# A change to a kernel

A Trainium2 kernel in Tile for eight cores. Each change is traced through the code before it is run; then its result is given, and at the end why.

## The inputs

From the reference program:

~~~python
kernel_name = 'mk_macaron_d1_jaxref_r8_9f22a4'
_drawn_inputs = setup_float32
def setup_float32(seed: int=0):
    np.random.seed(seed)
    _w = jnp.asarray
    def _L0_attn_setup():
        import jax, jax.numpy as jnp
        import numpy as np
        N_HEAD = 32
        ROPE_BASE = 10000.0
        def _rope_cos_sin(T, n_elem, dtype):
            theta = 1.0 / ROPE_BASE ** (jnp.arange(0, n_elem, 2, dtype=dtype) / n_elem)
            seq_idx = jnp.arange(T, dtype=dtype)
            idx_theta = jnp.outer(seq_idx, theta)
            idx_theta2 = jnp.concatenate([idx_theta, idx_theta], axis=-1)
            return (jnp.cos(idx_theta2), jnp.sin(idx_theta2))
        def _apply_rope(x, cos, sin):
            d2 = x.shape[-1] // 2
            rot = jnp.concatenate([-x[..., d2:], x[..., :d2]], axis=-1)
            return x * cos + rot * sin
        key = jax.random.key(0)
        k1, k2, k3, k4 = jax.random.split(key, 4)
        B, T, C = (1, 256, 512)
        s_in = 1.0 / np.sqrt(C)
        return {'x': jax.random.normal(k1, (B, T, C), jnp.float32), 'w_attn': jax.random.normal(k2, (3 * C, C), jnp.float32) * s_in, 'w_proj': jax.random.normal(k3, (C, C), jnp.float32) * s_in, 'adapter_wte': jax.random.normal(k4, (10, C), jnp.float32), 'gating': jnp.ones((1,), jnp.float32)}
    _L0_attn_in = _L0_attn_setup()
    def _L0_ffn_setup():
        import jax, jax.numpy as jnp
        import numpy as np
        HIDDEN = 512
        INTER = 1376
        def _ternary_quantize(w):
            scale = jnp.mean(jnp.abs(w))
            return jnp.clip(jnp.round(w / scale), -1.0, 1.0) * scale
        key = jax.random.key(0)
        kx, kg, ku, kd = jax.random.split(key, 4)
        x = jax.random.normal(kx, (2, 256, HIDDEN), dtype=jnp.float32)
        w_gate = _ternary_quantize(jax.random.normal(kg, (INTER, HIDDEN), dtype=jnp.float32) * 0.02)
        w_up = _ternary_quantize(jax.random.normal(ku, (INTER, HIDDEN), dtype=jnp.float32) * 0.02)
        w_down = _ternary_quantize(jax.random.normal(kd, (HIDDEN, INTER), dtype=jnp.float32) * 0.02)
        return {'x': x, 'w_gate': w_gate, 'w_up': w_up, 'w_down': w_down}
    _L0_ffn_in = _L0_ffn_setup()
    _d = {'L0_attn_x': _L0_attn_in['x'], 'L0_attn_w_attn': _L0_attn_in['w_attn'], 'L0_attn_w_proj': _L0_attn_in['w_proj'], 'L0_attn_adapter_wte': _L0_attn_in['adapter_wte'], 'L0_attn_gating': _L0_attn_in['gating'], 'L0_ffn_w_gate': _L0_ffn_in['w_gate'], 'L0_ffn_w_up': _L0_ffn_in['w_up'], 'L0_ffn_w_down': _L0_ffn_in['w_down']}
    _x0 = _d['L0_attn_x']
    _d['L0_attn_x'] = jax.random.normal(jax.random.fold_in(jax.random.key(0), 1), (4, 512, 512), dtype=_x0.dtype)
    del _x0
    return _d
def setup_float32(seed=0):
    import zlib
    import numpy as np
    out = dict(_drawn_inputs(seed))
    spreads = {}
    factors = {}
    for name, (base, spread) in spreads.items():
        noise = np.random.default_rng([zlib.crc32(name.encode()), seed]).standard_normal(out[name].shape)
        drawn = base * np.exp(spread * noise) if base else spread * noise
        out[name] = jnp.asarray(drawn.astype(out[name].dtype))
    for name, factor in factors.items():
        out[name] = (out[name] * factor).astype(out[name].dtype)
    return out
def setup_inputs():
    return {k: jnp.asarray(v).astype(jnp.bfloat16) for k, v in setup_float32(0).items()}
~~~

## The kernel

This version passes the check below.

~~~python
import numpy as np
import ml_dtypes
import concourse.bass as bass
import concourse.tile as tile
from concourse import mybir
from concourse.libnrt import (
    PhysicalAddress,
    get_dma_mask_from_physical,
    logical_to_physical_core_id,
)
BF = mybir.dt.bfloat16
F32 = mybir.dt.float32
I8 = mybir.dt.int8
ALU = mybir.AluOpType
AF = mybir.ActivationFunctionType
AX = mybir.AxisListType
LIMIT = 16.0 * 64.0**2
HF = 0.5 - 2.0**-17
I_TILES = [i * 128 for i in range(8)] + [992, 1120, 1248]
def input_shard_spec():
    return {"L0_attn_x": (("core_a", "core_b"), None, None)}
def _consts():
    ident = np.eye(128)
    r = np.arange(128)
    rot = r[:, None] == (r[None, :] ^ 8)
    mav = (r[:, None] // 16) == (r[None, :] // 16)
    tri = r[None, :] >= r[:, None]
    sel = np.zeros((128, 128))
    for a in range(10):
        sel[a, a::16] = 1
    par = np.stack([(r // 16) % 2 == 0, (r // 16) % 2 == 1], 1)
    ones = np.zeros((128, 2, 32))
    ones[:, 0, 0:16] = 1
    ones[:, 1, 16:32] = 1
    theta = 1.0 / 10000.0 ** (np.arange(0, 16, 2, dtype=np.float32) / np.float32(16))
    ang = np.outer(np.arange(512, dtype=np.float32), theta.astype(np.float32)).astype(np.float32)
    ang = np.concatenate([ang, ang], -1)
    cos, sin = np.cos(ang).T, np.sin(ang).T
    sgn = np.where(np.arange(16) < 8, -1.0, 1.0)[:, None]
    low = np.where(r[None, :] <= r[:, None], 3e38, -3e38)
    blk = r[:, None] // 16 == np.arange(32)[None, :]
    parts = [
        ident, rot, np.tile(cos, (8, 1)), np.tile(sin * sgn, (8, 1)), mav, tri, sel, par, ones.reshape(128, 64), low, blk
    ]
    names = ["ident", "rot", "cos", "sin", "mav", "tri", "sel", "par", "ones", "low", "blk"]
    offs, o = {}, 0
    for n, p in zip(names, parts):
        offs[n] = (o, o + p.shape[1])
        o += p.shape[1]
    return np.concatenate([p.astype(np.float32) for p in parts], 1).astype(ml_dtypes.bfloat16), offs
def kernel(tc, ins, outs):
    nc = tc.nc
    x, w_attn, w_proj = ins["L0_attn_x"], ins["L0_attn_w_attn"], ins["L0_attn_w_proj"]
    adapter, gating = ins["L0_attn_adapter_wte"], ins["L0_attn_gating"]
    w_gate, w_up, w_down = ins["L0_ffn_w_gate"], ins["L0_ffn_w_up"], ins["L0_ffn_w_down"]
    out = outs[0]
    cdata, coff = _consts()
    cdram = nc.inline_tensor(cdata, name="cdata")
    from contextlib import ExitStack
    with ExitStack() as es:
        P = es.enter_context(tc.sbuf_pool(name="persist", bufs=1))
        W = es.enter_context(tc.sbuf_pool(name="work", bufs=2))
        PR = es.enter_context(tc.sbuf_pool(name="probs", bufs=11))
        ordered = {
            mybir.EngineType.PE,
            mybir.EngineType.Activation,
            mybir.EngineType.DVE,
            mybir.EngineType.Pool,
            mybir.EngineType.SP,
        }
        pT = es.enter_context(tc.psum_pool(name="pT", bufs=2))
        pS = es.enter_context(tc.psum_pool(name="pS", bufs=2))
        pC = es.enter_context(tc.psum_pool(name="pC", bufs=2))
        def T(shape, dt=BF, name=None):
            return P.tile(shape, dt, name=name)
        xn_in = [T([128, 2, 4, 128], name=f"xn_in{p}") for p in range(2)]
        y_in = [T([128, 2, 2, 128], name=f"y_in{p}") for p in range(2)]
        every = [T([128, 8, 512], name=f"every{p}") for p in range(2)]
        part1 = ExitStack()
        part1.enter_context(tc.manual_schedule(engines=ordered))
        consts = T([128, cdata.shape[1]], name="consts")
        cid = coff["rot"][0]
        def C(n, rows=128):
            a, b = coff[n]
            return consts[0:rows, a:b]
        ident = C("ident")
        wrm = T([128, 512], name="wrm")
        nc.vector.memset(wrm[:], 0.0)
        neghalf = T([128, 1], F32, name="neghalf")
        nc.vector.memset(neghalf[:], -0.5)
        euler = T([128, 1], F32, name="euler")
        nc.vector.memset(euler[:], 2.718281828459045)
        onesf = T([128, 128], name="onesf")
        nc.vector.memset(onesf[:], 1.0)
        nhf = T([128, 1], F32, name="nhf")
        nc.vector.memset(nhf[:], -HF)
        dummy = T([1, 1], F32, name="dummy")
        ha = nc.scalar.partition_id() % 2
        xt = T([128, 2, 512], name="xt")
        for p in range(2):
            nc.scalar.dma_start(out=xt[:, p, :], in_=x[0, bass.ds(ha * 128 + p * 256, 128), :])
        nc.scalar.dma_start(out=consts[:, 0:cid], in_=cdram[:, 0:cid])
        nc.scalar.activation(out=dummy[:], in_=neghalf[0:1, :], func=AF.Silu)
        wgT = T([128, 4, 1376], name="wgT")
        wuT = T([128, 4, 1376], name="wuT")
        wdT = T([128, 11, 512], name="wdT")
        def load_gu(i0, i1):
            for w, t in ((w_gate, wgT), (w_up, wuT)):
                nc.sync.dma_start_transpose(out=t[:, :, i0:i1], in_=w[i0:i1, :])
        def load_d(a, n):
            i0 = I_TILES[a]
            nc.sync.dma_start_transpose(out=wdT[:, a : a + n, :], in_=w_down[:, i0 : i0 + n * 128])
        load_gu(0, 256)
        load_gu(256, 512)
        load_gu(512, 1024)
        load_d(0, 4)
        load_gu(1024, 1376)
        load_d(4, 4)
        load_d(8, 3)
        hs = nc.sync.partition_id() % 2
        waT = T([128, 3, 4, 256], name="waT")
        wvT = waT[:, 2]
        for w in (1, 0, 2):
            nc.sync.dma_start_transpose(out=waT[:, w], in_=w_attn[bass.ds(hs * 256 + w * 512, 256), :])
        nc.sync.dma_start(out=consts[:, cid:], in_=cdram[:, cid:])
        ad = T([10, 512], name="ad")
        nc.sync.dma_start(out=ad[:], in_=adapter[:, :])
        gt = T([128, 1], name="gt")
        nc.sync.dma_start(out=gt[:], in_=gating.rearrange("(a b) -> a b", a=1).broadcast_to([128, 1]))
        wp = T([128, 4, 512], name="wp")
        nc.sync.dma_start(out=wp[:], in_=w_proj.rearrange("(b p) c -> p b c", p=128))
        def layernorm_T(src, dst, src2=None):
            st = W.tile([128, 6], F32, name="st")
            mv = W.tile([128, 2], F32, name="mv")
            rs = W.tile([128, 1], F32, name="rs")
            xn = W.tile([128, 512], BF, name="xn")
            nc.vector.bn_stats(out=st[:], in_=src)
            nc.vector.bn_aggr(out=mv[:], in_=st[:])
            nc.vector.tensor_scalar(rs[:], mv[:, 1:2], 1e-5, None, op0=ALU.add)
            nc.gpsimd.tensor_tensor(out=rs[:], in0=rs[:], in1=neghalf[:], op=ALU.pow)
            yield
            nc.vector.tensor_scalar(xn[:], src if src2 is None else src2, mv[:, 0:1], rs[:], op0=ALU.subtract, op1=ALU.mult)
            ps = pT.tile([128, 4, 128], BF, name="ptx", tag="pT")
            for k in range(4):
                nc.tensor.transpose(ps[:, k, :], xn[:, k * 128 : k * 128 + 128], ident)
            yield
            nc.vector.tensor_copy(out=dst, in_=ps[:])
        def run(*gens):
            gens = list(gens)
            while gens:
                for g in list(gens):
                    if next(g, StopIteration) is StopIteration:
                        gens.remove(g)
        def ffn_mm(its, xnT, nt, pool, cols=None):
            ps = pool.tile([128, len(its), 2, nt], F32, name="gu", tag="pS" if pool is pS else "pT")
            for c in cols or (slice(0, nt),):
                for a, it in enumerate(its):
                    i0 = I_TILES[it]
                    for w, wt in enumerate((wgT, wuT)):
                        for k in range(4):
                            nc.tensor.matmul(
                                ps[:, a, w, c],
                                lhsT=wt[:, k, i0 : i0 + 128],
                                rhs=xnT(k, c),
                                start=k == 0,
                                stop=k == 3,
                            )
            return ps
        def ffn_act(ps, its, nt):
            q = len(its)
            shp = [128, q, nt]
            nm = f"{q * nt}"
            s = W.tile(shp, F32, name="silu", tag="silu" + nm)
            v = W.tile(shp, F32, name="vv", tag="vv" + nm)
            c = W.tile(shp, F32, name="clip", tag="clip" + nm)
            w8 = W.tile(shp, I8, name="w8", tag="w8" + nm)
            g, u = ps[:, :, 0, :], ps[:, :, 1, :]
            nc.scalar.activation(out=s[:], in_=g, func=AF.Silu, scale=1.0 / 128)
            nc.vector.tensor_tensor(out=v[:], in0=s[:], in1=u, op=ALU.mult)
            nc.vector.tensor_scalar(c[:], v[:], -HF, 0.0, op0=ALU.add, op1=ALU.max)
            nc.vector.scalar_tensor_tensor(out=w8[:], in0=v[:], scalar=HF, in1=c[:], op0=ALU.add, op1=ALU.min)
            return w8
        def ffn_body(groups, mm, nt, iq, down):
            w8s = []
            for i in range(len(groups) + 2):
                if i < len(groups):
                    w8s.append(ffn_act(mm(i), groups[i], nt))
                if 1 <= i <= len(groups):
                    its = groups[i - 1]
                    nc.scalar.mul(out=iq[:, its[0] : its[0] + len(its), :], in_=w8s[i - 1][:], mul=128.0)
                if i >= 2:
                    down(groups[i - 2])
                yield
        def ffn_out(ps, resid, dst, half=None, n=512):
            c = W.tile([128, n], F32, name="clip2", tag=f"clip2{n}")
            w8 = W.tile([128, n], I8, name="w82", tag=f"w82{n}")
            nc.scalar.activation(out=c[:], in_=ps, func=AF.Relu, bias=nhf[:], scale=1.0)
            nc.vector.scalar_tensor_tensor(out=w8[:], in0=ps, scalar=HF, in1=c[:], op0=ALU.add, op1=ALU.min)
            yield
            nc.vector.scalar_tensor_tensor(out=dst, in0=w8[:], scalar=0.5, in1=resid, op0=ALU.mult, op1=ALU.add)
            if half is not None:
                yield
                nc.scalar.mul(out=half, in_=w8[:], mul=0.5)
        IT_PAIRS = [[0, 1], [2, 3], [4, 5], [6, 7], [8, 9], [10]]
        warm = pS.tile([128, 512], F32, name="warm", tag="pS")
        for i in range(12):
            nc.tensor.matmul(warm[:], lhsT=wrm[:, 0:128], rhs=wrm[:], start=True, stop=True)
        xnT1 = T([128, 4, 2, 128], name="xnT1")
        run(*[layernorm_T(xt[:, p, :], xnT1[:, :, p, :]) for p in range(2)])
        nc.gpsimd.memset(every[0][:].bitcast(F32), 0.0)
        nc.gpsimd.memset(every[1][:].bitcast(F32), 0.0)
        vz = T([128, 4, 8, 96], name="vz")
        nc.gpsimd.memset(vz[:].bitcast(F32), 0.0)
        pa = [T([128, 32, 16], name=f"pa{p}") for p in range(2)]
        for p in range(2):
            nc.gpsimd.memset(pa[p][:].bitcast(F32), 0.0)
        nc.gpsimd.memset(wdT[0:32, 8, :], 0.0)
        iq1 = [T([128, 11, 128], name=f"iq1{t}") for t in range(2)]
        x1 = T([128, 2, 512], F32, name="x1")
        acc = [pC.tile([128, 512], F32, name=f"down{t}", tag="pC") for t in range(2)]
        w8s, pools = {}, [0]
        def M(t, i):
            pools[0] += 1
            pool = pS if pools[0] % 2 else pT
            w8s[t, i] = ffn_mm(IT_PAIRS[i], lambda k, c: xnT1[:, k, t, c], 128, pool)
        def A(t, i):
            w8s[t, i] = ffn_act(w8s[t, i], IT_PAIRS[i], 128)
        def U(t, i):
            M(t, i)
            A(t, i)
        def V(t, i):
            its = IT_PAIRS[i]
            nc.scalar.mul(out=iq1[t][:, its[0] : its[0] + len(its), :], in_=w8s.pop((t, i))[:], mul=128.0)
        def D(t, *pairs):
            for i in pairs:
                for it in IT_PAIRS[i]:
                    nc.tensor.matmul(
                        acc[t][:], lhsT=iq1[t][:, it, :], rhs=wdT[:, it, :], start=it == 0, stop=it == 10
                    )
        U(0, 0), U(0, 1), V(0, 0), U(1, 0), V(0, 1), U(1, 1), V(1, 0), U(0, 2), V(1, 1), U(0, 3), V(0, 2)
        D(0, 0, 1), U(1, 2), V(0, 3), U(0, 4), V(1, 2), U(0, 5), V(0, 4), U(1, 3), V(0, 5)
        D(0, 2, 3), U(1, 4), V(1, 3), D(0, 4, 5)
        def me(arm):
            lg = arm.logical
            base = lg - lg % 8
            phys = lambda r: logical_to_physical_core_id(base + r, arm.node_id_4, trn_type="TRN2")
            return lg % 8, phys
        def masks(ps, pds):
            taken, res = 0, []
            per = 16 // len(pds)
            for pd in pds:
                free = get_dma_mask_from_physical(ps, pd) & ~taken
                mine = [e for e in range(16) if free >> e & 1][:per]
                assert len(mine) == per, (ps, pd, free)
                m = sum(1 << e for e in mine)
                taken |= m
                res.append(m)
            return res
        def transfer(src, dst, pd, mask, sem):
            pa = PhysicalAddress.from_phys(pd)
            return bass.RemoteDMATransfer(
                dma_engine_mask=mask,
                srcs=[src],
                dsts=[bass.Dst(dst, rid=pa.rid, pnc=pa.pnc, write_sem=sem)],
            )
        def pair_send(parts, sem, acquire):
            for arm in tc.SwitchCoreId([mybir.EngineType.Pool], n=128):
                rank, phys = me(arm)
                h = rank % 2
                ps = phys(rank)
                members = [rank - h, rank - h + 1]
                ms = masks(ps, [phys(m) for m in members])
                trs = []
                for dh, (m, mask) in enumerate(zip(members, ms)):
                    src, dst = parts(h, dh)
                    trs.append(transfer(src, dst, phys(m), mask, sem.sem))
                cc.remote_dma_fused(trs)
            cc.wait_inc(sem, 16, acquire=[acquire])
        xnT2 = [T([128, 4, 128], name=f"xnT2{p}") for p in range(2)]
        wpT = T([128, 4, 512], name="wpT")
        def wp_T():
            for k2 in range(2):
                ps = pT.tile([128, 2, 4, 128], BF, name="ptw", tag="pT")
                for k in range(2):
                    for b in range(4):
                        kk = 2 * k2 + k
                        nc.tensor.transpose(ps[:, k, b, :], wp[:, b, kk * 128 : kk * 128 + 128], ident)
                nc.scalar.copy(out=wpT[:, 2 * k2 : 2 * k2 + 2, :], in_=ps[:].rearrange("p k b o -> p k (b o)"))
                yield
        def send_xn(p):
            pair_send(lambda h, dh: (xnT2[p][:], xn_in[p][:, h]), cc.sems[p], xn_in[p][:])
        half1 = T([128, 2, 512], name="half1")
        out0, out1 = (ffn_out(acc[p][:], xt[:, p, :], x1[:, p, :], half1[:, p, :] if p else None) for p in range(2))
        ln0, ln1 = (layernorm_T(x1[:, p, :], xnT2[p][:]) for p in range(2))
        adT = T([128, 4, 10], name="adT")
        akb = T([128, 2, 8, 16], name="akb")
        av = T([10, 256], name="av")
        avb = T([128, 2, 128], name="avb")
        def adapter_kv():
            ps = pT.tile([128, 4, 16], BF, name="ptad", tag="pT")
            for kc in range(4):
                nc.tensor.transpose(ps[:, kc, 0:10], ad[:, kc * 128 : kc * 128 + 128], ident[0:10, 0:10])
            nc.vector.tensor_copy(out=adT[:], in_=ps[:, :, 0:10])
            yield
            psk = pT.tile([128, 2, 10], F32, name="psk", tag="pT")
            for c in range(2):
                for kc in range(4):
                    nc.tensor.matmul(
                        psk[:, c, :],
                        lhsT=waT[:, 1, kc, c * 128 : c * 128 + 128],
                        rhs=adT[:, kc, :],
                        start=kc == 0,
                        stop=kc == 3,
                    )
            nc.vector.memset(akb[:], 0.0)
            for c in range(2):
                nc.vector.tensor_tensor(
                    out=akb[:, c, :, 0:10],
                    in0=psk[:, c, :].unsqueeze(1).broadcast_to([128, 8, 10]),
                    in1=C("mav").rearrange("p (h a) -> p h a", h=8)[:, :, 0:10],
                    op=ALU.mult,
                )
            yield
            psv = pT.tile([128, 256], F32, name="psv", tag="pT")
            for kc in range(4):
                nc.tensor.matmul(psv[0:10], lhsT=adT[:, kc, :], rhs=wvT[:, kc], start=kc == 0, stop=kc == 3)
            nc.vector.tensor_scalar(av[:], psv[0:10], gt[0:10], None, op0=ALU.mult)
            yield
            psv2 = pT.tile([128, 2, 128], F32, name="psv2", tag="pT")
            nc.tensor.matmul(psv2[:], lhsT=C("sel", 10), rhs=av[:], start=True, stop=True)
            nc.vector.tensor_tensor(
                out=avb[:], in0=psv2[:], in1=C("mav").unsqueeze(1).broadcast_to([128, 2, 128]), op=ALU.mult
            )
            yield
        q8 = T([128, 2, 512], name="q8")
        kz = T([128, 2, 2, 512], name="kz")
        parf = T([128, 2], F32, name="parf")
        sqs = T([128, 2, 2, 512], name="sqs")
        ones = C("ones").rearrange("p (a b) -> p a b", a=2)
        tri = C("tri")
        yT = [T([128, 2, 2, 128], name=f"yT{p}") for p in range(2)]
        paT = [T([128, 2, 256], name=f"paT{p}") for p in range(2)]
        def vproj(p):
            xi = xn_in[p]
            for b in range(2):
                ps = pT.tile([128, 8, 2, 16], F32, name="psv_", tag="pT")
                for kc in range(4):
                    nc.tensor.matmul(ps[:], lhsT=xi[:, b, kc, :], rhs=wvT[:, kc], start=kc == 0, stop=kc == 3)
                dst = vz[:, 2 * p + b].rearrange("p a (e y) -> p a e y", e=2)
                (nc.vector.tensor_copy if p else nc.scalar.copy)(out=dst[:, :, :, 0:16], in_=ps[:])
                yield
        def qk(p, w):
            xi = xn_in[p]
            tok = slice(p * 256, p * 256 + 256)
            ps = pT.tile([128, 2, 256], F32, name="psqk", tag="pT")
            for c in range(2):
                for kc in range(4):
                    nc.tensor.matmul(
                        ps[:, c, :],
                        lhsT=waT[:, w, kc, c * 128 : c * 128 + 128],
                        rhs=xi[:, :, kc, :],
                        start=kc == 0,
                        stop=kc == 3,
                    )
            raw = W.tile([128, 2, 256], BF, name="raw")
            nc.scalar.copy(out=raw[:], in_=ps[:])
            if p:
                nc.gpsimd.tensor_tensor(out=sqs[:, 1 - w, :, tok], in0=raw[:], in1=raw[:], op=ALU.mult)
            else:
                nc.scalar.activation(out=sqs[:, 1 - w, :, tok], in_=raw[:], func=AF.Square)
            yield
            ps2 = pT.tile([128, 2, 256], F32, name="psrot", tag="pT")
            nc.tensor.matmul(ps2[:], lhsT=C("rot"), rhs=raw[:], start=True, stop=True)
            t1 = W.tile([128, 2, 256], BF, name="t1")
            t2 = W.tile([128, 2, 256], BF, name="t2")
            cos, sin = (C(n)[:, tok].unsqueeze(1).broadcast_to([128, 2, 256]) for n in ("cos", "sin"))
            (nc.gpsimd if p or not w else nc.vector).tensor_tensor(out=t1[:], in0=raw[:], in1=cos, op=ALU.mult)
            nc.vector.tensor_tensor(out=t2[:], in0=ps2[:], in1=sin, op=ALU.mult)
            if w == 0:
                nc.vector.tensor_tensor(out=q8[:, :, tok], in0=t1[:], in1=t2[:], op=ALU.add)
            else:
                nc.vector.tensor_tensor(out=t1[:], in0=t1[:], in1=t2[:], op=ALU.add)
                nc.vector.tensor_scalar(kz[:, :, 0, tok], t1[:], C("par")[:, 0:1], None, op0=ALU.mult)
                if p:
                    nc.vector.tensor_scalar(kz[:, :, 1, tok], t1[:], C("par")[:, 1:2], None, op0=ALU.mult)
                else:
                    nc.scalar.activation(out=kz[:, :, 1, tok], in_=t1[:], func=AF.Copy, scale=parf[:, 1:2])
            yield
        def adapter_attn(p):
            ps = pT.tile([128, 2, 16, 16], F32, name="psas", tag="pT")
            for b in range(2):
                for c in range(2):
                    nc.tensor.matmul(
                        ps[:, b, 8 * c : 8 * c + 8, :],
                        lhsT=q8[:, c, (2 * p + b) * 128 : (2 * p + b + 1) * 128],
                        rhs=akb[:, c],
                        start=True,
                        stop=True,
                    )
            s = ps[:].rearrange("p b h a -> p (b h) a")[:, :, 0:10]
            mx = W.tile([128, 32], F32, name="amx")
            e = W.tile([128, 32, 10], F32, name="aexp")
            nc.vector.tensor_reduce(out=mx[:], in_=s, axis=AX.X, op=ALU.max)
            nc.vector.tensor_tensor(
                out=e[:], in0=s, in1=mx[:].unsqueeze(2).broadcast_to([128, 32, 10]), op=ALU.subtract
            )
            yield
            nc.scalar.activation(out=e[:], in_=e[:], func=AF.Exp, scale=512.0**-0.5)
            sm = W.tile([128, 32], F32, name="asum")
            yield
            nc.vector.tensor_reduce(out=sm[:], in_=e[:], axis=AX.X, op=ALU.add)
            nc.vector.reciprocal(out=sm[:], in_=sm[:])
            nc.vector.tensor_tensor(
                out=pa[p][:, :, 0:10], in0=e[:], in1=sm[:].unsqueeze(2).broadcast_to([128, 32, 10]), op=ALU.mult
            )
            yield
            pst = pT.tile([128, 2, 2, 128], BF, name="ptpa", tag="pT")
            for b in range(2):
                for c in range(2):
                    nc.tensor.transpose(
                        pst[:, c, b, :],
                        pa[p][:, b * 16 + c * 8 : b * 16 + c * 8 + 8, :].rearrange("p h a -> p (h a)"),
                        ident,
                    )
            nc.vector.tensor_copy(out=paT[p][:], in_=pst[:].rearrange("p c b q -> p c (b q)"))
            yield
        ssm = T([64, 2, 2], F32, name="ssm")
        flag = T([1, 1], mybir.dt.int32, name="flag")
        esc = T([128, 2], F32, name="esc")
        guard = {}
        def bounds(p):
            ps = pT.tile([64, 2, 256], F32, name="ssq", tag="pT")
            for w in range(2):
                for c in range(2):
                    nc.tensor.matmul(
                        ps[32 * c : 32 * c + 32, w, :],
                        lhsT=C("blk"),
                        rhs=sqs[:, w, c, p * 256 : p * 256 + 256],
                        start=True,
                        stop=True,
                        tile_position=(0, 32 * c),
                    )
            nc.vector.tensor_reduce(out=ssm[:, p, :], in_=ps[:], axis=AX.X, op=ALU.max)
        def decide(p):
            b2 = W.tile([64, 2], F32, name="b2")
            ok = W.tile([64, 1], BF, name="ok")
            if p:
                nc.vector.tensor_tensor(out=b2[:], in0=ssm[:, 0, :], in1=ssm[:, 1, :], op=ALU.max)
            bb = b2 if p else ssm[:, 0, :]
            nc.vector.tensor_scalar(ok[:], bb[:, 0:1], bb[:, 1:2], LIMIT, op0=ALU.mult, op1=ALU.is_le)
            ps = pT.tile([128, 1], F32, name="cnt", tag="pT")
            nc.tensor.matmul(ps[:], lhsT=onesf[0:64, :], rhs=ok[:], start=True, stop=True)
            nc.vector.tensor_scalar(esc[:, p : p + 1], ps[:], 63.5, 0.25, op0=ALU.is_gt, op1=ALU.mult)
            if p:
                nc.vector.tensor_scalar(flag[:], ps[0:1], 63.5, None, op0=ALU.is_lt)
        def load_flag():
            guard["rv"] = nc.values_load(
                flag[:],
                engines=(mybir.EngineType.Pool, mybir.EngineType.PE, mybir.EngineType.DVE),
                min_val=0,
                max_val=1,
                skip_runtime_bounds_check_because="a comparison",
            )
        def exact(p):
            with tc.If(guard["rv"] > 0):
                for b in range(2):
                    for c in range(2):
                        nk = (2 * p + b + 1) * 128
                        q0 = (2 * p + b) * 128
                        acc = pC.tile([128, 128], F32, name="accx", tag="pC")
                        for hd in range(8):
                            m, hi = hd // 2, hd % 2
                            rows = slice(32 * m, 32 * m + 32)
                            ps = pS.tile([128, 512], F32, name="sx", tag="pS")
                            nc.tensor.matmul(
                                ps[:, 0:nk],
                                lhsT=q8[rows, c, q0 : q0 + 128],
                                rhs=kz[rows, c, hi, 0:nk],
                                start=True,
                                stop=True,
                                tile_position=(32 * m, 0),
                            )
                            nc.vector.tensor_tensor(
                                out=ps[:, nk - 128 : nk], in0=ps[:, nk - 128 : nk], in1=C("low"), op=ALU.min
                            )
                            mx = W.tile([128, 1], F32, name="mxx")
                            z = W.tile([128, 1], F32, name="zx")
                            ex = W.tile([128, 512], F32, name="ex", tag="clip2512")
                            pr = W.tile([128, 512], BF, name="prx", tag="xn")
                            nc.vector.tensor_reduce(out=mx[:], in_=ps[:, 0:nk], axis=AX.X, op=ALU.max)
                            nc.vector.tensor_scalar(
                                ex[:, 0:nk], ps[:, 0:nk], mx[:], 0.25, op0=ALU.subtract, op1=ALU.mult
                            )
                            nc.gpsimd.tensor_tensor(
                                out=ex[:, 0:nk], in0=euler[:].broadcast_to([128, nk]), in1=ex[:, 0:nk], op=ALU.pow
                            )
                            nc.vector.tensor_reduce(out=z[:], in_=ex[:, 0:nk], axis=AX.X, op=ALU.add)
                            nc.vector.reciprocal(out=z[:], in_=z[:])
                            nc.vector.tensor_scalar(pr[:, 0:nk], ex[:, 0:nk], z[:], None, op0=ALU.mult)
                            pt = pT.tile([128, 4, 128], BF, name="ptxx", tag="pT")
                            for kb in range(nk // 128):
                                nc.tensor.transpose(pt[:, kb, :], pr[:, kb * 128 : kb * 128 + 128], ident)
                            prT = W.tile([128, 4, 128], BF, name="prT", tag="raw")
                            nc.vector.tensor_copy(out=prT[:, 0 : nk // 128], in_=pt[:, 0 : nk // 128])
                            for kb in range(nk // 128):
                                nc.tensor.matmul(
                                    acc[32 * m : 32 * m + 32, :],
                                    lhsT=vz[:, kb, 4 * c + m, 32 * hi : 32 * hi + 32],
                                    rhs=prT[:, kb, :],
                                    start=hi == 0 and kb == 0,
                                    stop=hi == 1 and kb == nk // 128 - 1,
                                    tile_position=(0, 32 * m),
                                    skip_group_check=True,
                                )
                        ax = W.tile([128, 128], F32, name="ax")
                        nc.vector.tensor_copy(out=ax[:], in_=acc[:])
                        ya = pT.tile([128, 128], F32, name="yax", tag="pT")
                        nc.tensor.matmul(
                            ya[:], lhsT=avb[:, c, :], rhs=paT[p][:, c, b * 128 : b * 128 + 128], start=True, stop=True
                        )
                        nc.vector.tensor_tensor(out=yT[p][:, b, c, :], in0=ax[:], in1=ya[:], op=ALU.add)
        def scores(p, c, u, un):
            e = u % 2
            tot = un[-1][3] + un[-1][2]
            ps = pS.tile([128, 2, 512], F32, name="sc", tag="pS")
            for kb, qs, n, off in un:
                for hi in range(2):
                    m = 2 * (u // 2) + hi
                    rows = slice(32 * m, 32 * m + 32)
                    nc.tensor.matmul(
                        ps[:, hi, off : off + n],
                        lhsT=kz[rows, c, e, kb * 128 : kb * 128 + 128],
                        rhs=q8[rows, c, 256 * p + qs : 256 * p + qs + n],
                        start=True,
                        stop=True,
                        tile_position=(32 * m, 0),
                    )
            pr = PR.tile([128, 2, 512], BF, name="pr")
            nc.scalar.activation(out=pr[:, :, 0:tot], in_=ps[:, :, 0:tot], func=AF.Exp, scale=esc[:, p : p + 1])
            if un[0][0] == 2 * p:
                d = pr[:].rearrange("p h (b x) -> p h b x", x=256)[:, :, :, 0:128]
                nc.vector.tensor_tensor(
                    out=d, in0=d, in1=tri.unsqueeze(1).unsqueeze(1).broadcast_to([128, 2, 2, 128]), op=ALU.mult
                )
            return pr
        def nosync(after, before):
            tc.add_manual_dep(
                after.ins,
                before.ins.name,
                mybir.DependencyInfo(mybir.DependencyClass.NoSync, mybir.DependencyReason.DATA),
                reason="accumulation start",
            )
        firsts = {}
        def pv(p, c, un, prs, nz):
            nkb = 2 * p + 2
            for kb, qs, n, off in un:
                for hi in range(2):
                    for z in range(2):
                        for m in range(4):
                            mm = nc.tensor.matmul(
                                nz[32 * m : 32 * m + 32, z, qs : qs + n],
                                lhsT=ones[:, hi, :] if z else vz[:, kb, 4 * c + m, 32 * hi : 32 * hi + 32],
                                rhs=prs[2 * (m // 2) + hi][:, m % 2, off : off + n],
                                start=kb == 0 and hi == 0 and z == 0,
                                stop=kb == nkb - 1 and hi == 1,
                                tile_position=(0, 32 * m),
                                skip_group_check=True,
                            )
                            if kb == 0 and hi == 0 and z == 0:
                                firsts[p, c, m] = mm
                            else:
                                nosync(mm, firsts[p, c, m])
        def norm(p, c, nz):
            ya = pT.tile([128, 256], F32, name="ya", tag="pT")
            nc.tensor.matmul(ya[:], lhsT=avb[:, c, :], rhs=paT[p][:, c, :], start=True, stop=True)
            rz = W.tile([128, 256], F32, name="rz")
            nc.scalar.activation(out=rz[:], in_=nz[:, 1, :], func=AF.Ln)
            last = nc.scalar.activation(out=rz[:], in_=rz[:], func=AF.Exp, scale=-1.0)
            nc.vector.tensor_tensor(out=rz[:], in0=nz[:, 0, :], in1=rz[:], op=ALU.mult)
            nc.vector.tensor_tensor(
                out=yT[p][:, :, c, :],
                in0=rz[:].rearrange("p (b q) -> p b q", b=2),
                in1=ya[:].rearrange("p (b q) -> p b q", b=2),
                op=ALU.add,
            )
            return last
        SHAPES = [
            [[(0, 0, 256, 0), (1, 128, 128, 256)]],
            [[(0, 0, 256, 0), (1, 0, 256, 256)], [(2, 0, 256, 0), (3, 128, 128, 256)]],
        ]
        batches = [(p, c, un) for p in range(2) for c in range(2) for un in SHAPES[p]]
        nzs = {}
        def attention(plan):
            def flush(late):
                (p, c, un), prs = late
                if un is SHAPES[p][0]:
                    nzs[p, c] = pC.tile([128, 2, 256], F32, name="nz", tag="pC")
                pv(p, c, un, prs, nzs[p, c])
            late = None
            for b, (p, c, un) in enumerate(batches):
                prs = []
                for m in range(4):
                    prs.append(scores(p, c, m, un))
                    if m == 1 and late:
                        flush(late)
                    for f in plan.pop((b, m), ()):
                        f()
                late = (p, c, un), prs
            flush(late)
            assert not plan, plan
        def send_y(p):
            pair_send(lambda h, dh: (yT[p][:, dh], y_in[p][:, h]), cc.sems[2 + p], y_in[p][:])
        x2 = T([128, 2, 512], F32, name="x2")
        fin = T([128, 2, 512], name="fin")
        xnT3 = [T([128, 4, 128], name=f"xnT3{p}") for p in range(2)]
        def proj(p, pj, start):
            for kc in range(4):
                nc.tensor.matmul(
                    pj[:],
                    lhsT=y_in[p][:, kc // 2, kc % 2, :],
                    rhs=wpT[:, kc, :],
                    start=start and kc == 0,
                    stop=kc == 3,
                )
        def proj_ln0():
            pj = pT.tile([128, 512], F32, name="pj", tag="pT")
            proj(0, pj, True)
            nc.vector.tensor_tensor(out=x2[:, 0, :], in0=pj[:], in1=x1[:, 0, :], op=ALU.add)
            yield from layernorm_T(x2[:, 0, :], xnT3[0][:])
        def proj_ln1():
            pj = pC.tile([128, 512], F32, name="pj", tag="pC")
            nc.tensor.matmul(pj[:], lhsT=ident, rhs=xt[:, 1, :], start=True, stop=False)
            nc.tensor.matmul(pj[:], lhsT=ident, rhs=half1[:, 1, :], start=False, stop=False)
            yield
            proj(1, pj, False)
            nc.scalar.copy(out=x2[:, 1, :], in_=pj[:])
            yield from layernorm_T(pj[:], xnT3[1][:], x2[:, 1, :])
        def ffn2(p):
            iq2 = W.tile([128, 11, 128], BF, name="iq2")
            ac = pC.tile([128, 512], F32, name="dn2", tag="pC")
            def down(its):
                for it in its:
                    nc.tensor.matmul(ac[:], lhsT=iq2[:, it, :], rhs=wdT[:, it, :], start=it == 0, stop=it == 10)
            yield from ffn_body(
                IT_PAIRS,
                lambda i: ffn_mm(IT_PAIRS[i], lambda k, c: xnT3[p][:, k, c], 128, pT if i % 2 else pS),
                128,
                iq2,
                down,
            )
            yield from ffn_out(ac[:], x2[:, p, :], fin[:, p, :])
        def gather(p):
            for arm in tc.SwitchCoreId([mybir.EngineType.Pool], n=128):
                rank, phys = me(arm)
                if rank != 0:
                    ps, pd = phys(rank), phys(0)
                    cc.remote_dma_fused(
                        [transfer(fin[:, p, :], every[p][:, rank], pd, get_dma_mask_from_physical(ps, pd), cc.sems[4 + p].sem)]
                    )
                else:
                    n_eng = sum(bin(get_dma_mask_from_physical(phys(r), phys(0))).count("1") for r in range(1, 8))
                    cc.wait_inc(cc.sems[4 + p], n_eng, acquire=[every[p][:]])
            nc.sync.dma_start(out=out[0, 256 * p : 256 * p + 128, :], in_=fin[:, p, :])
            for r in range(1, 8):
                t0 = 256 * p + (r % 2) * 128
                nc.sync.dma_start(out=out[r // 2, t0 : t0 + 128, :], in_=every[p][:, r, :])
        def chain(*gs):
            for g in gs:
                yield from g
        akv, a0, a1 = adapter_kv(), adapter_attn(0), adapter_attn(1)
        q0, q1, k0, k1, v0, v1 = qk(0, 0), qk(1, 0), qk(0, 1), qk(1, 1), vproj(0), vproj(1)
        l0, l1 = proj_ln0(), proj_ln1()
        def st(*gs):
            return [lambda g=g: next(g, None) for g in gs]
        def bd(p):
            return [lambda: bounds(p), lambda: decide(p)]
        def dense(n):
            ps = pS.tile([128, 512], F32, name="warm", tag="pS")
            for _ in range(n):
                nc.tensor.matmul(ps[:], lhsT=wrm[:, 0:128], rhs=wrm[:], start=True, stop=True)
        wpt = wp_T()
        next(out0)
        M(1, 5)
        D(1, 0, 1)
        V(1, 4)
        run(out0)
        next(ln0)
        cc = es.enter_context(
            tc.collective(
                replica_groups=[list(range(8))],
                shared_outs=[t[:] for t in (*xn_in, *y_in, *every)],
                sems=6,
            )
        )
        A(1, 5)
        D(1, 2, 3)
        V(1, 5)
        nc.scalar.preload_act_table_set("natural_log_exp_and_others")
        dense(3)
        next(ln0)
        run(ln0)
        send_xn(0)
        D(1, 4, 5)
        next(out1)
        next(out1)
        next(ln1)
        run(wpt)
        dense(2)
        nc.vector.tensor_copy(out=parf[:], in_=C("par"))
        next(k0)
        next(ln1)
        run(ln1)
        send_xn(1)
        next(q0)
        for f in st(k0, v0, q0) + [lambda: bounds(0)] + st(k1, akv, v0) + [lambda: decide(0)] + st(q1, akv, k1, q1):
            f()
        for f in st(akv, akv, akv):
            f()
        run(out0)
        run(out1)
        part1.close()
        plan = {
            (0, 0): bd(1),
            (0, 1): st(v1),
            (0, 2): st(v1),
            (0, 3): st(a0),
            (1, 0): st(a0),
            (1, 1): st(a0),
            (1, 2): st(a0),
            (1, 3): [load_flag],
            (2, 0): [lambda: norm(0, 0, nzs[0, 0])],
            (2, 2): [lambda: norm(0, 1, nzs[0, 1])],
            (3, 0): [lambda: exact(0), lambda: send_y(0)],
            (3, 1): st(a1),
            (3, 2): st(a1),
            (3, 3): st(a1),
            (4, 0): st(a1),
            (4, 2): [lambda: norm(1, 0, nzs[1, 0])],
            (4, 3): st(l0),
            (5, 0): st(l0),
            (5, 2): st(l0),
        }
        attention(plan)
        last_exp = norm(1, 1, nzs[1, 1])
        for g in (akv, a0, a1, q0, q1, k0, k1, v0, v1, l0, wpt):
            assert next(g, None) is None
        es.enter_context(tc.issue_after(last_exp.ins))
        nc.scalar.preload_act_table(AF.Silu)
        f0, f1 = ffn2(0), ffn2(1)
        next(f0)
        exact(1)
        send_y(1)
        next(l1)
        next(f0)
        next(f0)
        next(l1)
        next(f0)
        next(l1)
        next(f0)
        next(f0)
        run(l1)
        run(f0)
        gather(0)
        run(f1)
        gather(1)
~~~

## The check

Each version is built for the chip and then run in the instruction-level simulator with its race detector on. The run must end, and the outputs must be finite and agree with the reference within bounds. A version can fail by a data race, a semaphore race, a deadlock, NaN or inf, wrong values, a read of memory that it has not written, or a refusal by the build. The simulator fills memory that was never written with NaN and refuses most reads of bytes that still belong to an earlier tile. Tile gives a tile its slot at its first write; tiles of one tag take their slots in the order in which the code first writes them, while other ready work may be reordered; a deadlock over slots is found when the kernel is built.

## Change 1, to the kernel above

~~~diff
--- before.py
+++ after.py
@@ -60,7 +60,7 @@
     with ExitStack() as es:
         P = es.enter_context(tc.sbuf_pool(name="persist", bufs=1))
         W = es.enter_context(tc.sbuf_pool(name="work", bufs=2))
-        PR = es.enter_context(tc.sbuf_pool(name="probs", bufs=11))
+        PR = es.enter_context(tc.sbuf_pool(name="probs", bufs=8))
         ordered = {
             mybir.EngineType.PE,
             mybir.EngineType.Activation,
@@ -463,11 +463,12 @@
             )
         def exact(p):
             with tc.If(guard["rv"] > 0):
+                accs = pC.tile([128, 4, 128], F32, name="accx", tag="pC")
                 for b in range(2):
                     for c in range(2):
                         nk = (2 * p + b + 1) * 128
                         q0 = (2 * p + b) * 128
-                        acc = pC.tile([128, 128], F32, name="accx", tag="pC")
+                        acc = accs[:, 2 * b + c, :]
                         for hd in range(8):
                             m, hi = hd // 2, hd % 2
                             rows = slice(32 * m, 32 * m + 32)
@@ -513,19 +514,19 @@
                                     skip_group_check=True,
                                 )
                         ax = W.tile([128, 128], F32, name="ax")
-                        nc.vector.tensor_copy(out=ax[:], in_=acc[:])
+                        nc.vector.tensor_copy(out=ax[:], in_=acc)
                         ya = pT.tile([128, 128], F32, name="yax", tag="pT")
                         nc.tensor.matmul(
                             ya[:], lhsT=avb[:, c, :], rhs=paT[p][:, c, b * 128 : b * 128 + 128], start=True, stop=True
                         )
                         nc.vector.tensor_tensor(out=yT[p][:, b, c, :], in0=ax[:], in1=ya[:], op=ALU.add)
         def scores(p, c, u, un):
-            e = u % 2
+            e = u // 2
             tot = un[-1][3] + un[-1][2]
             ps = pS.tile([128, 2, 512], F32, name="sc", tag="pS")
             for kb, qs, n, off in un:
                 for hi in range(2):
-                    m = 2 * (u // 2) + hi
+                    m = 2 * (u % 2) + hi
                     rows = slice(32 * m, 32 * m + 32)
                     nc.tensor.matmul(
                         ps[:, hi, off : off + n],
@@ -551,25 +552,25 @@
                 reason="accumulation start",
             )
         firsts = {}
-        def pv(p, c, un, prs, nz):
+        def pv(p, c, un, e, prs, nz):
             nkb = 2 * p + 2
             for kb, qs, n, off in un:
-                for hi in range(2):
-                    for z in range(2):
-                        for m in range(4):
-                            mm = nc.tensor.matmul(
-                                nz[32 * m : 32 * m + 32, z, qs : qs + n],
-                                lhsT=ones[:, hi, :] if z else vz[:, kb, 4 * c + m, 32 * hi : 32 * hi + 32],
-                                rhs=prs[2 * (m // 2) + hi][:, m % 2, off : off + n],
-                                start=kb == 0 and hi == 0 and z == 0,
-                                stop=kb == nkb - 1 and hi == 1,
-                                tile_position=(0, 32 * m),
-                                skip_group_check=True,
-                            )
-                            if kb == 0 and hi == 0 and z == 0:
-                                firsts[p, c, m] = mm
-                            else:
-                                nosync(mm, firsts[p, c, m])
+                for z in range(2):
+                    first = kb == 0 and e == 0 and z == 0
+                    for m in range(4):
+                        mm = nc.tensor.matmul(
+                            nz[32 * m : 32 * m + 32, z, qs : qs + n],
+                            lhsT=ones[:, e, :] if z else vz[:, kb, 4 * c + m, 32 * e : 32 * e + 32],
+                            rhs=prs[m // 2][:, m % 2, off : off + n],
+                            start=first,
+                            stop=kb == nkb - 1 and e == 1,
+                            tile_position=(0, 32 * m),
+                            skip_group_check=True,
+                        )
+                        if first:
+                            firsts[p, c, m] = mm
+                        else:
+                            nosync(mm, firsts[p, c, m])
         def norm(p, c, nz):
             ya = pT.tile([128, 256], F32, name="ya", tag="pT")
             nc.tensor.matmul(ya[:], lhsT=avb[:, c, :], rhs=paT[p][:, c, :], start=True, stop=True)
@@ -588,24 +589,24 @@
             [[(0, 0, 256, 0), (1, 128, 128, 256)]],
             [[(0, 0, 256, 0), (1, 0, 256, 256)], [(2, 0, 256, 0), (3, 128, 128, 256)]],
         ]
-        batches = [(p, c, un) for p in range(2) for c in range(2) for un in SHAPES[p]]
+        batches = [(p, c, un, e) for p in range(2) for c in range(2) for un in SHAPES[p] for e in range(2)]
         nzs = {}
         def attention(plan):
             def flush(late):
-                (p, c, un), prs = late
-                if un is SHAPES[p][0]:
+                (p, c, un, e), prs = late
+                if (p, c) not in nzs:
                     nzs[p, c] = pC.tile([128, 2, 256], F32, name="nz", tag="pC")
-                pv(p, c, un, prs, nzs[p, c])
+                pv(p, c, un, e, prs, nzs[p, c])
             late = None
-            for b, (p, c, un) in enumerate(batches):
+            for b, (p, c, un, e) in enumerate(batches):
                 prs = []
-                for m in range(4):
-                    prs.append(scores(p, c, m, un))
-                    if m == 1 and late:
-                        flush(late)
-                    for f in plan.pop((b, m), ()):
+                for m in range(2):
+                    prs.append(scores(p, c, 2 * e + m, un))
+                    for f in plan.pop(2 * b + m, ()):
                         f()
-                late = (p, c, un), prs
+                if late:
+                    flush(late)
+                late = (p, c, un, e), prs
             flush(late)
             assert not plan, plan
         def send_y(p):
@@ -708,37 +709,35 @@
         dense(2)
         nc.vector.tensor_copy(out=parf[:], in_=C("par"))
         next(k0)
+        next(q0)
+        next(k0)
         next(ln1)
         run(ln1)
         send_xn(1)
-        next(q0)
-        for f in st(k0, v0, q0) + [lambda: bounds(0)] + st(k1, akv, v0) + [lambda: decide(0)] + st(q1, akv, k1, q1):
+        for f in [lambda: next(q0, None), lambda: bounds(0)] + st(v0, v0) + [lambda: decide(0)] + st(k1, akv, q1):
             f()
-        for f in st(akv, akv, akv):
-            f()
-        run(out0)
         run(out1)
         part1.close()
         plan = {
-            (0, 0): bd(1),
-            (0, 1): st(v1),
-            (0, 2): st(v1),
-            (0, 3): st(a0),
-            (1, 0): st(a0),
-            (1, 1): st(a0),
-            (1, 2): st(a0),
-            (1, 3): [load_flag],
-            (2, 0): [lambda: norm(0, 0, nzs[0, 0])],
-            (2, 2): [lambda: norm(0, 1, nzs[0, 1])],
-            (3, 0): [lambda: exact(0), lambda: send_y(0)],
-            (3, 1): st(a1),
-            (3, 2): st(a1),
-            (3, 3): st(a1),
-            (4, 0): st(a1),
-            (4, 2): [lambda: norm(1, 0, nzs[1, 0])],
-            (4, 3): st(l0),
-            (5, 0): st(l0),
-            (5, 2): st(l0),
+            0: st(akv),
+            1: st(k1, akv),
+            2: st(q1, akv),
+            3: bd(1) + st(akv),
+            4: st(v1, a0),
+            5: st(v1, a0),
+            6: st(a0),
+            7: st(a0),
+            8: [load_flag, lambda: norm(0, 0, nzs[0, 0])],
+            10: [lambda: norm(0, 1, nzs[0, 1])],
+            12: [lambda: exact(0), lambda: send_y(0)],
+            13: st(a1),
+            14: st(a1),
+            15: st(a1),
+            16: st(a1),
+            18: [lambda: norm(1, 0, nzs[1, 0])],
+            20: st(l0),
+            21: st(l0),
+            23: st(l0),
         }
         attention(plan)
         last_exp = norm(1, 1, nzs[1, 1])
~~~

### Trace

1. The diff, hunk by hunk.
- `PR` drops from 11 to 8 bufs of `pr`.
- `exact`: one `accs` [128,4,128] F32 replaces four `accx` tiles, tag pC; `acc` is now an AP slice.
- `scores`: `e = u // 2`, `m = 2 * (u % 2) + hi`.
- `pv`: takes `e`, loops z and m, and reads `prs[m // 2][:, m % 2]`.
- `batches`: 12 entries carrying e. `flush` runs after both scores. Plan keys become 2b+m.
- Prologue: `next(q0)` and a second `next(k0)` precede ln1's send. akv, k1 and q1 tails move into the plan. `run(out0)` is removed.
- Plan: keys 0..23.

2. Do `scores` and `pv` still agree on heads? Batch (p,c,un,e) calls u=2e and u=2e+1. For u=3: e=1, m=2,3, stored in prs[1] at hi 0,1. `pv` reads m=3 as prs[1][:,1], with vz columns 32:64 and ones[:,1]. For u=0: m=0,1, e=0, prs[0], vz columns 0:32. `vproj` puts values at 0:16 and 48:64 of 96, so column 48 is row 16 of the second slice, matching ones[:,1] at 16:32. All eight (m,e) pairs appear once per c.

3. Accumulation bits. nz is 2*256*4 = 2048 bytes, one bank. `first` holds at kb=0, e=0, z=0, with qs=0, n=256. It clears a quadrant's bits in the bank. z=1, e=0, kb=0 then finds clear bits and overwrites 256 columns; everything later adds. In p=1 the order is un0 e0, un0 e1, un1 e0, un1 e1, so kb=0 e=1 comes after the start and adds. Could a z=1 or e=1 matmul be scheduled ahead of the start that clears it? Every non-first matmul gets `nosync(mm, firsts[p, c, m])`, and firsts is filled at z=0 before z=1 is traced. That edge keeps the start ahead, and the Trainium skill (PSUM) has matmuls start and complete in program order.

4. Row tiles in scores: hi=0 and hi=1 land in banks 0 and 1 of `ps` (512 fp32 each). For u=0 these are row tiles 0 and 1, for u=1 row tiles 2 and 3 in another slot. Within one bank of one tile only one row tile writes, so no two row tiles meet there. Slot reuse passes through the Exp read.

5. `pr` lifetime: two tiles per batch, with the previous two still held until `flush(late)`. At most 4 are needed before a release, against 8. Written columns: tot = 384 for p=0 and for un1, 512 for un0. The tri view touches 0:128 and 256:384, both inside 384. pv reads off+n up to 384 or 512. Nothing unwritten is read.

6. nz against norm. b0,b1 are (0,0); b2,b3 (0,1); b4..b7 (1,0); b8..b11 (1,1). b1 is flushed at the end of batch 2, norm(0,0) is key 8 (batch 4). b3 is flushed at the end of batch 4, norm(0,1) is key 10 (batch 5, m=0). b7 is flushed at the end of batch 8, norm(1,0) is key 18 (batch 9, m=0). b11 is flushed after the loop, before norm(1,1). Every norm sees a finished group.

7. pC slots, two. nz(0,0) and nz(0,1) hold both. nz(1,0) is first written at the end of batch 5, after norm(0,0) has been traced. `accs` at key 12 needs the other slot, which norm(0,1) at key 10 frees. nz(1,1) comes at the end of batch 9 and takes accs' slot. Does exact(0) now need two slots while nz(1,0) stays open? The four accx tiles are one tile, so one slot is enough. After the loop: accs of exact(1), pj of l1, then ac of `ffn2(0)`, first written at its third `next`; nz(1,0) and nz(1,1) are released by then. No cycle over slots.

8. `accs` content: 4*128*4 = 2048 bytes, one bank; banks total pT 2, pS 4, pC 2, so 8. Each group starts at hi=0, kb=0 and clears a quadrant's bits over all four slices. Could the next group's start in quadrant 0 pass this group's hd=1 matmuls, since the columns are disjoint? The start needs its prT, tag raw with 2 slots, whose first writes are in order; hd=8's prT waits for release of hd=6's, behind the earlier ones. hd=1 is long done. Cleared slices keep their data, and `tensor_copy(out=ax[:], in_=acc)` reads finished sums. DVE reads against PE writes in the same bank are within one tensor and serialized by Tile.

9. Is that branch taken? q and k head norms squared are around 16, their maxima far below a product of 65536, so flag is expected 0. The default path does not rest on step 8.

10. The group nz(1,0) is now open across the If: firsts[1,0,m] before it, flushes of b5..b7 after. Do NoSync edges over an If build? `issue_after(last_exp.ins)` already draws NoSync edges from Activation instructions after exact(1)'s If back to last_exp before it. The edge type crosses a block in the passing version. Nothing inside the If touches nz(1,0), which holds its slot.

11. Prologue operands. `parf` is copied before the second `next(k0)`, which uses parf[:,1:2]. bounds(0) reads sqs for w=0 and 1, written by stage 1 of q0 and k0. v0 has two stages, both run. q0's second stage runs before bounds. decide(0) writes esc[:,0] before part1 closes. `run(out0)` was already exhausted earlier, so its removal takes nothing. out1 keeps its final half1 write.

12. Manual order and slots. pT order: psqk k0, psqk q0, psrot k0, ptx ln1, psrot q0, ssq, psv_, psv_, cnt, psqk k1, ptad, psqk q1. psrot k0 needs psqk k0 released by its raw copy, earlier on Activation. ptx needs psqk q0's copy, also earlier. The raw tag: k0 and q0 live together (2 slots); k1 waits for k0's stage 2 and q1 for q0's, both traced earlier.

13. Remote order: k0/q0 now stand before send_xn(1) and depend on xn_in[0], acquired by send_xn(0)'s wait. Each core issues send_xn(0) before needing its partner's data, so the pair cannot wait in a circle. ln1's pow was traced in the earlier `next(ln1)`.

14. Plan reads. k1 stage 2 at key 1 and q1 stage 2 at key 2 precede p=1 scores at key 8. bounds(1)/decide(1) at key 3 follow stage 1 of both and write esc[:,1] and flag before load_flag at key 8. akv: adT before the plan, akb key 0, av key 1, avb key 2. a0 at keys 4 to 7 ends with paT[0] before norm at 8. v1 at keys 4,5 precedes kb=2 in flush b6. a1 at 13 to 16 precedes 18. l0 gets three steps at 20, 21, 23; y_in[0] comes from send_y at 12.

15. No fault was found. The riskiest new access is nz(1,0) accumulating across exact(0)'s If while accs takes the only other pC slot; norm(0,1) at key 10 frees that slot, and the `nosync` on `firsts[p, c, m]` holds the start first. The forecast is that the version passes.

Verdict before the run: it passes the check (chance of passing: 84 in 100).

### Result

The version passed the check.

## Why change 1 passed

A near version deadlocked:

~~~text
concourse.bass_interp.DeadlockException: Deadlock detected!
Tile accx_1272 (needed by I-1271, BassTileConditionalBlock from kernel.py::465) is waiting for a slot of tag 'pC' of pool 'pC' (bufs=2); only 1 of that tag's slots is held (by nz_1232), but this control-flow block can't start until as many are free as its body uses.
If the tiles on a line above must be live at the same time, raise bufs= for their tag or give some of them another tag.
Core 0, ins I-1904, BassTileSwitchBlock from kernel.py::267 deadlocked waiting for instruction I-1737, InstTensorTensor from kernel.py::521 to complete in instruction I-1904
[cut]
~~~

From that version to this one (the hunks that bear on the fault; 5 others are left out):

~~~diff
--- before.py
+++ after.py
@@ -464,9 +464,10 @@
         def exact(p):
             with tc.If(guard["rv"] > 0):
+                accs = pC.tile([128, 4, 128], F32, name="accx", tag="pC")
                 for b in range(2):
                     for c in range(2):
                         nk = (2 * p + b + 1) * 128
                         q0 = (2 * p + b) * 128
-                        acc = pC.tile([128, 128], F32, name="accx", tag="pC")
+                        acc = accs[:, 2 * b + c, :]
                         for hd in range(8):
                             m, hi = hd // 2, hd % 2
@@ -586,27 +586,27 @@
             )
             return last
-        units = [
-            (p, c, kb, es)
-            for p in range(2)
-            for c in range(2)
-            for kb in range(2 * p + 2)
-            for es in ([[0, 1]] if kb == 2 * p + 1 else [[0], [1]])
+        SHAPES = [
+            [[(0, 0, 256, 0), (1, 128, 128, 256)]],
+            [[(0, 0, 256, 0), (1, 0, 256, 256)], [(2, 0, 256, 0), (3, 128, 128, 256)]],
         ]
+        batches = [(p, c, un, e) for p in range(2) for c in range(2) for un in SHAPES[p] for e in range(2)]
         nzs = {}
         def attention(plan):
-            late = []
-            def flush():
-                (p, c, kb, es), pr = late.pop(0)
+            def flush(late):
+                (p, c, un, e), prs = late
                 if (p, c) not in nzs:
                     nzs[p, c] = pC.tile([128, 2, 256], F32, name="nz", tag="pC")
-                pv(p, c, kb, es, pr, nzs[p, c])
-            for i, u in enumerate(units):
-                late.append((u, scores(*u)))
-                for f in plan.pop(i, ()):
-                    f()
-                if len(late) > 2:
-                    flush()
-            while late:
-                flush()
+                pv(p, c, un, e, prs, nzs[p, c])
+            late = None
+            for b, (p, c, un, e) in enumerate(batches):
+                prs = []
+                for m in range(2):
+                    prs.append(scores(p, c, 2 * e + m, un))
+                    for f in plan.pop(2 * b + m, ()):
+                        f()
+                if late:
+                    flush(late)
+                late = (p, c, un, e), prs
+            flush(late)
             assert not plan, plan
         def send_y(p):
@@ -725,17 +726,17 @@
             4: st(v1, a0),
             5: st(v1, a0),
-            6: st(a0) + [load_flag],
+            6: st(a0),
             7: st(a0),
-            8: [lambda: norm(0, 0, nzs[0, 0])],
-            9: [lambda: norm(0, 1, nzs[0, 1])],
-            10: [lambda: exact(0), lambda: send_y(0)],
-            11: st(a1),
-            12: st(a1),
+            8: [load_flag, lambda: norm(0, 0, nzs[0, 0])],
+            10: [lambda: norm(0, 1, nzs[0, 1])],
+            12: [lambda: exact(0), lambda: send_y(0)],
             13: st(a1),
             14: st(a1),
-            15: [lambda: norm(1, 0, nzs[1, 0])],
-            16: st(l0),
-            17: st(l0),
-            19: st(l0),
+            15: st(a1),
+            16: st(a1),
+            18: [lambda: norm(1, 0, nzs[1, 0])],
+            20: st(l0),
+            21: st(l0),
+            23: st(l0),
         }
         attention(plan)
~~~

The easiest place to break was `exact(0)`, because its `If` now stands inside an open accumulation. `nz(1,0)` is first written by the flush at the end of batch 5, and `exact(0)` follows at key 12 (batch 6). Tag pC has two slots. `nz(1,0)` holds one, and `norm(0,1)` at key 10 frees the other.

The rule comes from the message: a control-flow block "can't start until as many are free as its body uses". The line that meets it is `accs = pC.tile([128, 4, 128], F32, name="accx", tag="pC")`, one bank of 2048 bytes in one slot.

The near version allocated `acc = pC.tile([128, 128], F32, name="accx", tag="pC")` four times in the block, so the body evidently used both slots. Its unit 6, the first of (1,0), was flushed at i = 8, and `exact(0)` came at key 10. The slot held by `nz_1232` is thus likely that of `nz(1,0)`. Its release needs `norm(1,0)`, traced behind the block at key 15.

In the kernel before the change, four `accx` tiles were safe: `exact(0)` ran at (3, 0), and the flush that first wrote `nz(1,0)` came at (3, 1).

On a chip. No chip run of this version is shown, and a pass in the simulator leaves that open.

The trace in hindsight. The forecast was right. Step 7 decided it: it asked whether `exact(0)` needs two slots while `nz(1,0)` is open, and closed that on one tile taking one slot. It did not state that a block waits for all its body's slots at once; the near version's message supplies that.

Step 8 is false in "hd=8's prT": `for hd in range(8)` ends at 7. The tile that waits for hd=6's slot is the next group's hd=0.

The result settles step 10's inference, for this build, that `nosync` edges may span the `If`. Step 9's flag value of 0 is an estimate from the input distribution. No printed run shows the branch taken, so step 8's interleaving inside it is not run.

To carry over. When a conditional block is moved to a point where an accumulation from the same PSUM tag is open, count all the slots its body uses against those free at its start, since in this build the block waits for them together.
